# A change to a kernel

A Trainium2 kernel in raw Bass. Each change is traced through the code before it is run; then its result is given, and at the end why.

## The inputs

From the reference program:

~~~python
kernel_name = 'mk_adaln_d1_jaxref_r8_2598e1'
~~~

The reference program's inputs, by name, type and shape:

~~~text
L0_attn_x: float32 [16, 256, 256]
L0_attn_w0: float32 [2, 128, 128]
L0_attn_w1: float32 [2, 128, 128]
L0_attn_w2: float32 [2, 128, 128]
L0_attn_W_qkv: float32 [256, 768]
L0_attn_W_lr: float32 [256, 6]
L0_attn_b_lr: float32 [6]
L0_attn_W_proj: float32 [256, 256]
L0_attn_onorm_w: float32 [128]
L0_ffn_gate_w: float32 [64, 256]
L0_ffn_w_gate: float32 [64, 176, 256]
L0_ffn_w_up: float32 [64, 176, 256]
L0_ffn_w_down: float32 [64, 256, 176]
L0_ffn_sh_gate: float32 [352, 256]
L0_ffn_sh_up: float32 [352, 256]
L0_ffn_sh_down: float32 [256, 352]
L0_c: float32 [16, 256]
L0_wmod: float32 [256, 1536]
~~~

## The kernel

This version passes the check below. Parts that the changes do not touch are left out, as marked.

~~~python
from contextlib import ExitStack
import numpy as np
import concourse.bass as bass
from concourse import mybir
F32 = mybir.dt.float32
BF16 = mybir.dt.bfloat16
I32 = mybir.dt.int32
ACT = mybir.ActivationFunctionType
ALU = mybir.AluOpType
AX_X = mybir.AxisListType.X
P = 128
B, L, D = 16, 256, 256
H, HD = 2, 128
KD = D // P
N = B * L
UPB = L // P
# ... lines 17 to 21 left out
E, TOPK = 64, 6
F, FS = 176, 352
CAP = 2 * ((N * TOPK + E - 1) // E)
CT = CAP // P
TT = N // P
NT = -(-((N * TOPK + E * (P - 1)) // P) // P) * P
# ... lines 28 to 45 left out
class Sig:
    def __init__(self, sems, name, per, step=1, ahead=False):
        self.sem = sems.take(name)
# ... lines 49 to 51 left out
    def at(self, it, j):
        return (it * self.per + (self.off + j)) * self.step
    def before(self, it, j):
        return (it * self.per + (self.off - self.per + j)) * self.step
def pipelined(eng, its, order, stages):
    deep = max(lag for _, lag in order)
    def body(it):
        for s, lag in order:
            item = it - lag
            if s in stages and (not isinstance(item, int) or 0 <= item < its):
                stages[s](item)
    for it in range(deep):
        body(it)
    with eng.Fori(deep, its) as it:
        body(it)
    for it in range(its, its + deep):
        body(it)
def make_identity(nc, pool, ident, done, value=1.0):
    pool.memset(ident, 0.0).then_inc(done, 1)
    pool.wait_ge(done, 1)
    pool.affine_select(out=ident, in_=ident, compare_op=ALU.not_equal, fill=value, base=0,
                       pattern=[[-1, P]], channel_multiplier=1).then_inc(done, 1)
def phase_modulation(nc, T):
    with ExitStack() as ctx:
        sems = ctx.enter_context(PhaseSems(nc))
        def sb(name, shape, dt=F32):
            return ctx.enter_context(nc.sbuf_tensor("m_" + name, shape, dt))
# ... lines 79 to 111 left out
        def _(v):
# ... lines 113 to 118 left out
            step(v.tensor_scalar(ec[:, :], ec[:, :], 1.0, None, ALU.add))
# ... lines 120 to 125 left out
            step(v.tensor_scalar(scales, scales, 1.0, None, ALU.add))
# ... lines 127 to 130 left out
            step(v.tensor_scalar(sgn[:, :, :], sgn[:, :, :], 2.0, -1.0, ALU.mult, ALU.add))
            step(v.tensor_tensor(gates, sgn[:, :, :], mag[:, :, :], ALU.mult))
            v.drain().then_inc(dve_done, 1)
def phase_qkv(nc, T):
    STATS, NORMALISE, MODULATE, TURNH, QKV, SILU, NORM, TURNY = range(8)
    ORDER = ((STATS, 0), (QKV, 1), (NORM, 2), (NORMALISE, 0), (MODULATE, 0), (TURNY, 2), (SILU, 1), (TURNH, 0))
    with ExitStack() as ctx:
        sems = ctx.enter_context(PhaseSems(nc))
        def sb(name, shape, dt=F32):
            return ctx.enter_context(nc.sbuf_tensor("q_" + name, shape, dt))
        def ps(name, shape, dt=F32):
            return ctx.enter_context(nc.psum_tensor("q_" + name, shape, dt))
        def sig(name, per, step=1, ahead=False):
            return Sig(sems, "q_" + name, per, step, ahead)
        ident = sb("ident", [P, P])
# ... lines 146 to 166 left out
        psH = ps("psH", [P, UPB, KD, P])
        psQ = ps("psQ", [P, UPB, 1024])
        psT = ps("psT", [P, 1024])
# ... lines 170 to 202 left out
        def _(sp):
            def load(b):
                sp.dma_start(x[:, :, :], xv[bass.ds(b, 1), :, :, :].rearrange("b p u d -> (b p) u d")).then_inc(x_in.sem, 16)
                for j, dst in ((1, scale1), (0, shift)):
                    src = T["mod"][bass.ds(b, 1), j, :].broadcast_to([P, D])
# ... lines 208 to 220 left out
            def store(it):
                sp.wait_ge(out_t.sem, out_t.before(it, 2))
                sp.sem_inc(t_free.sem, 1)
                for u in range(UPB):
# ... lines 225 to 229 left out
                    sp.dma_start(T["kv"][bass.ds(row, P), :], y[:, u, D:3 * D]).then_inc(out_kv.sem, 16)
                    sp.dma_start(T["zlr"][bass.ds(row, P), :], zl[:, u, :]).then_inc(out_kv.sem, 16)
                for u in range(UPB):
# ... lines 233 to 235 left out
                    sp.dma_start(T["qkvT"][:, :, bass.ds(row, P)].rearrange("j d t -> d j t"),
# ... lines 237 to 239 left out
            pipelined(sp, B, ORDER, {TURNH: next_load, TURNY: store})
# ... lines 241 to 243 left out
        def _(pool):
            make_identity(nc, pool, ident[:, :], id_done)
# ... lines 246 to 251 left out
            def modulate(it):
# ... lines 253 to 257 left out
                pool.wait_ge(hps.sem, hps.before(it, 1))
                pool.tensor_tensor(hm[:, :, :], xn[:, :, :], shift[:, :].unsqueeze(1).broadcast_to([P, UPB, D]),
                                   ALU.add).then_inc(hd.sem, 1)
# ... lines 261 to 263 left out
            pipelined(pool, B, ORDER, {STATS: stats_root, MODULATE: modulate, NORM: norm_root})
        @block.tensor
        def _(pe):
# ... lines 267 to 271 left out
            def turn_h(it):
                pe.wait_ge(hd.sem, hd.at(it, 1))
                pe.wait_ge(hTd.sem, hTd.before(it, 1))
                for u in range(UPB):
                    for k in range(KD):
                        mm = pe.transpose(psH[:, u, k, :], hm[:, u, k * P:(k + 1) * P], ident[:, :])
                mm.then_inc(hps.sem, 1)
            def qkv(it):
                pe.wait_ge(hTd.sem, hTd.at(it, 1))
                for u in range(UPB):
                    pe.wait_ge(yd.sem, yd.before(it, u + 1))
                    pe.wait_ge(zd.sem, zd.before(it, u + 1))
# ... lines 284 to 289 left out
            def turn_y(it):
                for u in range(UPB):
                    pe.wait_ge(qkd.sem, qkd.at(it, u + 1))
                    pe.wait_ge(tTd.sem, tTd.before(it, 2) if u == 0 else tTd.at(it, 1))
                    for j in range(3 * H):
                        mm = pe.transpose(psT[:, j * P:(j + 1) * P], y[:, u, j * P:(j + 1) * P], ident[:, :])
                    mm.then_inc(tps.sem, 1)
            pipelined(pe, B, ORDER, {TURNH: turn_h, QKV: qkv, TURNY: turn_y})
        @block.scalar
        def _(act):
# ... lines 300 to 302 left out
            def evict_h(it):
                act.wait_ge(hps.sem, hps.at(it, 1))
                act.wait_ge(qps.sem, qps.before(it, 2))
                act.activation(hT[:, :, :, :].rearrange("p u k t -> p (u k t)"),
                               psH[:, :, :, :].rearrange("p u k t -> p (u k t)"), ACT.Copy).then_inc(hTd.sem, 1)
            def sigmoid(it):
                for u in range(UPB):
                    act.wait_ge(qps.sem, qps.at(it, u + 1))
                    act.wait_ge(yd.sem, yd.before(it, u + 1))
                    act.activation(ex[:, u, :], psQ[:, u, 0:768], ACT.Sigmoid).then_inc(exd.sem, 1)
            def square(it):
                for u in range(UPB):
                    act.wait_ge(yd.sem, yd.at(it, u + 1))
                    act.wait_ge(ssd.sem, ssd.before(it, u + 1))
                    act.activation(sq[:, u, :], y[:, u, 0:2 * D], ACT.Square).then_inc(sqd.sem, 1)
            def evict_y(it):
                act.wait_ge(t_free.sem, t_free.at(it, 1))
                for u in range(UPB):
                    act.wait_ge(tps.sem, tps.at(it, u + 1))
                    act.activation(tT[:, u, :, :].rearrange("p j t -> p (j t)"), psT[:, 0:3 * H * P], ACT.Copy).then_inc(tTd.sem, 1)
            pipelined(act, B, ORDER, {TURNH: evict_h, SILU: sigmoid, NORM: square, TURNY: evict_y})
        @block.vector
        def _(v):
# ... lines 326 to 329 left out
            def token_stats(it):
# ... lines 331 to 338 left out
                v.tensor_scalar(rstd[:, :], aggr[:, :, 1], 1e-5, None, ALU.add).then_inc(lv.sem, 1)
            def normalise(it):
                v.wait_ge(rs.sem, rs.at(it, 1))
                v.wait_ge(hps.sem, hps.before(it, 1))
# ... lines 343 to 345 left out
            def silu(it):
                v.wait_ge(y_free.sem, y_free.before(it, 1))
                for u in range(UPB):
                    v.wait_ge(exd.sem, exd.at(it, u + 1))
                    v.scalar_tensor_tensor(out=zl[:, u, :], in0=psQ[:, u, 768:768 + NLR], scalar=BASE_LR_INV,
                                           in1=blr[:, :], op0=ALU.add, op1=ALU.add).then_inc(zd.sem, 1)
                    v.tensor_tensor(y[:, u, :], psQ[:, u, 0:768], ex[:, u, :], ALU.mult).then_inc(yd.sem, 1)
            def sum_squares(it):
                for u in range(UPB):
                    v.wait_ge(sqd.sem, sqd.at(it, u + 1))
                    v.tensor_reduce(ssum[:, u, :], sq[:, u, :].rearrange("p (j d) -> p j d", d=HD),
                                    AX_X, ALU.add).then_inc(ssd.sem, 1)
            def norm_qk(it):
                v.wait_ge(nrd.sem, nrd.at(it, 1))
                v.tensor_scalar(nrm[:, :, :], nrm[:, :, :], 1e-5, None, ALU.add).then_inc(n1.sem, 1)
# ... lines 361 to 367 left out
            pipelined(v, B, ORDER, {STATS: token_stats, NORMALISE: normalise, SILU: silu, NORM: sum_squares,
                                    TURNY: norm_qk})
def phase_rates(nc, T):
    with ExitStack() as ctx:
        sems = ctx.enter_context(PhaseSems(nc))
        z, a, lr = (ctx.enter_context(nc.sbuf_tensor(n, [P, TT * NLR], F32)) for n in ("rz", "ra", "rl"))
# ... lines 374 to 383 left out
        def _(v):
# ... lines 385 to 388 left out
            v.scalar_tensor_tensor(out=lr[:, :], in0=z[:, :], scalar=0.0, in1=a[:, :],
                                   op0=ALU.max, op1=ALU.add).then_inc(s_lr, 1)
# ... lines 391 to 397 left out
PE_ORDER = (
# ... lines 399 to 402 left out
    ("back", 0, 1, 2, 1), ("grads_1", 0, 0), ("last", 1, 1, 1), ("grads_2", 0, 0), ("turn", 0, 0, 0, 1),
    ("grads_3", 0, 0), ("turn", 0, 0, 1, 0), ("last", 1, 1, 2), ("gram", 0, 0, 0), ("turn", 0, 0, 2, 1),
# ... lines 405 to 410 left out
    ("turn", 1, 0, 0, 1), ("grads_3", 1, 0), ("turn", 1, 0, 1, 0), ("last", 0, 0, 2), ("gram", 1, 0, 0),
    ("turn", 1, 0, 2, 1), ("row_sums", 1, 0), ("gram", 1, 0, 1), ("totals", 1, 0), ("read", 1, 1, 0),
# ... lines 413 to 444 left out
def phase_fast_weights(nc, T):
# ... lines 446 to 453 left out
    with ExitStack() as ctx:
        sems = ctx.enter_context(PhaseSems(nc))
        def sb(name, shape, dt=F32):
            return ctx.enter_context(nc.sbuf_tensor("f_" + name, shape, dt))
        def sig(name, per, step=1):
            return [Sig(sems, f"f_{name}{x}", per, step) for x in range(2)]
# ... lines 460 to 486 left out
        consts, preload, initn, firstsq, cleared, carrier = (sems.take("f_" + n) for n in (
            "consts", "preload", "initn", "firstsq", "cleared", "carrier"))
# ... lines 489 to 572 left out
        def _(pe):
# ... lines 574 to 629 left out
            def turn(x, it, m, b):
# ... lines 631 to 717 left out
            in_order(PE_ORDER, {
                "gate": gate, "hidden_back": hidden_back, "hidden_base": hidden_base, "grads_0": grads_0, "grads_1": grads_1, "grads_2": grads_2, "grads_3": grads_3, "turn": turn,
# ... lines 720 to 722 left out
        def _(act):
            def copy(dst, src, done, scale=1.0):
                act.activation(dst, src, ACT.Copy, scale=scale).then_inc(done.sem, 1)
# ... lines 726 to 765 left out
        def _(v):
# ... lines 767 to 772 left out
            for m in range(LOTS):
                v.tensor_reduce(wss[:, 0, m * Q:(m + 1) * Q], wsq[:, 0, m, :, :], AX_X, ALU.add).then_inc(initn, 1)
# ... lines 775 to 784 left out
            def slope(x, it):
                v.wait_ge(sgd[x].sem, sgd[x].at(it, 1))
                v.scalar_tensor_tensor(out=us[:, x, :], in0=prod[:, x, W0, 0:D], scalar=1.0, in1=sg[:, x, :],
                                       op0=ALU.add, op1=ALU.subtract).then_inc(usd[x].sem, 1)
# ... lines 789 to 819 left out
            def norms(x, it):
                v.wait_ge(n1[x].sem, n1[x].at(it, 1))
                v.tensor_scalar(nb[:, x, :], nb[:, x, :], 1e-7, None, ALU.add).then_inc(n2[x].sem, 1)
# ... lines 823 to 835 left out
            def update(x, it, m):
                v.wait_ge(t3p[x].sem, t3p[x].at(it, m + 1))
                v.tensor_tensor(WT[:, m, x, :, :], bank(x, m), weights(x, it)[1][m], ALU.add).then_inc(wud[x].sem, 1)
            def row_norms(x, it, m):
                v.wait_ge(wsqd[x].sem, wsqd[x].at(it, m + 1))
                v.tensor_reduce(wss[:, x, m * Q:(m + 1) * Q], wsq[:, x, m, :, :], AX_X, ALU.add).then_inc(wssd[x].sem, 1)
            def factors(x, it, m):
                cols = slice(m * Q, (m + 1) * Q)
                v.wait_ge(wn1[x].sem, wn1[x].at(it, m + 1))
                v.tensor_scalar(wnr[:, x, cols], wnr[:, x, cols], 1e-5, None, ALU.add).then_inc(wn2[x].sem, 1)
# ... lines 846 to 865 left out
        def _(pool):
            pool.memset(half[:, :], 0.5).then_inc(consts, 1)
            for n, (dst, value) in enumerate(((identb, 1.0), (identf, 1.0), (beta_i, BETA), (gamma_l, GAMMA_L))):
                pool.memset(dst[:, :], 0.0).then_inc(cleared, 1)
                pool.wait_ge(cleared, n + 1)
                pool.affine_select(out=dst[:, :], in_=dst[:, :], compare_op=ALU.not_equal, fill=value, base=0,
                                   pattern=[[-1, P]], channel_multiplier=1).then_inc(consts, 1)
            pool.memset(gamma_r[:, :, :], 0.0).then_inc(cleared, 1)
            pool.wait_ge(cleared, 5)
# ... lines 875 to 891 left out
def phase_project(nc, T):
    RMS, SCALE, TURNO, PROJ, STATS, NORMALISE, MODULATE, TURNH, LOGITS = range(9)
    ORDER = ((RMS, 0), (STATS, 1), (LOGITS, 2), (SCALE, 0), (TURNO, 0), (NORMALISE, 1), (MODULATE, 1),
             (PROJ, 0), (TURNH, 1))
    with ExitStack() as ctx:
        sems = ctx.enter_context(PhaseSems(nc))
        def sb(name, shape, dt=F32):
            return ctx.enter_context(nc.sbuf_tensor("p_" + name, shape, dt))
        def ps(name, shape, dt=F32):
            return ctx.enter_context(nc.psum_tensor("p_" + name, shape, dt))
        def sig(name, per, step=1, ahead=False):
            return Sig(sems, "p_" + name, per, step, ahead)
        ident = sb("ident", [P, P])
# ... lines 905 to 927 left out
        psA = ps("psA", [P, UPB, KD, P])
        psP = ps("psP", [P, UPB, D])
        psB = ps("psB", [P, UPB, KD, P])
        psL = ps("psL", [P, UPB, E])
        wload, id_done, consts, scaled, carrier = (sems.take("p_" + n) for n in (
            "wload", "ident", "consts", "scaled", "carrier"))
# ... lines 934 to 960 left out
        def rows(name, b):
            return T[name].rearrange("(b u p) n -> b p u n", b=B, p=P)[bass.ds(b, 1), :, :, :].rearrange("b p u n -> (b p) u n")
        @block.sync
        def _(sp):
            def load_o(b):
                sp.dma_start(o[:, :, :], rows("o", b)).then_inc(in_o.sem, 16)
            def load_attn(b):
                sp.dma_start(x[:, :, :], T["x"].rearrange("b (u p) d -> b p u d", p=P)[bass.ds(b, 1), :, :, :]
                             .rearrange("b p u d -> (b p) u d")).then_inc(in1.sem, 16)
                sp.dma_start(ga[:, :], T["mod"][bass.ds(b, 1), 2, :].broadcast_to([P, D])).then_inc(in1.sem, 16)
            def load_norm(b):
                for j, dst in ((4, scale1), (3, shift)):
                    sp.dma_start(dst[:, :], T["mod"][bass.ds(b, 1), j, :].broadcast_to([P, D])).then_inc(in2.sem, 16)
# ... lines 974 to 985 left out
            def attn_done(it):
                sp.wait_ge(out_x1.sem, out_x1.before(it, 1))
# ... lines 988 to 992 left out
            def norm_done(it):
                sp.wait_ge(out_h2.sem, out_h2.before(it, 1))
                sp.sem_inc(h2_free.sem, 1)
                sp.wait_ge(out_lg.sem, out_lg.before(it, 1))
# ... lines 997 to 1005 left out
            pipelined(sp, B, ORDER, {SCALE: o_done, PROJ: attn_done, MODULATE: norm_done, LOGITS: logits_done})
# ... lines 1007 to 1013 left out
        def _(pool):
            make_identity(nc, pool, ident[:, :], id_done)
# ... lines 1016 to 1020 left out
            def residual(it):
                pool.wait_ge(pgd.sem, pgd.at(it, 1))
                pool.wait_ge(x1_free.sem, x1_free.at(it, 1))
                pool.tensor_tensor(x1[:, :, :], pg[:, :, :], x[:, :, :], ALU.add).then_inc(x1d.sem, 1)
# ... lines 1025 to 1027 left out
            def modulate(it):
# ... lines 1029 to 1034 left out
                pool.wait_ge(htd.sem, htd.before(it, 1))
                pool.tensor_tensor(h2[:, :, :], xn[:, :, :], shift[:, :].unsqueeze(1).broadcast_to([P, UPB, D]),
                                   ALU.add).then_inc(hd.sem, 1)
            pipelined(pool, B, ORDER, {RMS: rms_root, STATS: stats_root, MODULATE: modulate, PROJ: residual})
        @block.tensor
        def _(pe):
# ... lines 1041 to 1045 left out
            def turn_o(it):
                pe.wait_ge(ond.sem, ond.at(it, 1))
                for u in range(UPB):
                    for k in range(KD):
                        mm = pe.transpose(psA[:, u, k, :], on[:, u, k * P:(k + 1) * P], ident[:, :])
# ... lines 1051 to 1057 left out
            def turn_h(it):
                pe.wait_ge(hd.sem, hd.at(it, 1))
                for u in range(UPB):
                    for k in range(KD):
                        mm = pe.transpose(psB[:, u, k, :], h2[:, u, k * P:(k + 1) * P], ident[:, :])
                mm.then_inc(htp.sem, 1)
            def logits(it):
                pe.wait_ge(htd.sem, htd.at(it, 1))
                pe.wait_ge(lgd.sem, lgd.before(it, 1))
# ... lines 1067 to 1070 left out
            pipelined(pe, B, ORDER, {TURNO: turn_o, PROJ: project, TURNH: turn_h, LOGITS: logits})
        @block.scalar
        def _(act):
            htd.prefill(act)
            act.preload_act_table_set(ACT_SET)
            def evict_o(it):
                act.wait_ge(otp.sem, otp.at(it, 1))
                act.activation(onT[:, :, :, :].rearrange("p u k t -> p (u k t)"),
                               psA[:, :, :, :].rearrange("p u k t -> p (u k t)"), ACT.Copy).then_inc(otd.sem, 1)
            def evict_h(it):
                act.wait_ge(htp.sem, htp.at(it, 1))
                act.wait_ge(lgp.sem, lgp.before(it, 1))
                act.activation(h2T[:, :, :, :].rearrange("p u k t -> p (u k t)"),
                               psB[:, :, :, :].rearrange("p u k t -> p (u k t)"), ACT.Copy).then_inc(htd.sem, 1)
            pipelined(act, B, ORDER, {TURNO: evict_o, TURNH: evict_h})
        @block.vector
        def _(v):
# ... lines 1088 to 1092 left out
            def rms(it):
# ... lines 1094 to 1096 left out
                v.tensor_reduce(oss[:, :], osq[:, :, :].rearrange("p u (h d) -> p (u h) d", d=HD), AX_X, ALU.add).then_inc(ossd.sem, 1)
                v.wait_ge(ossd.sem, ossd.at(it, 1))
                v.tensor_scalar(oss[:, :], oss[:, :], HD * 1e-5, None, ALU.add).then_inc(or1.sem, 1)
            def scale_o(it):
                v.wait_ge(or2.sem, or2.at(it, 1))
                v.wait_ge(otp.sem, otp.before(it, 1))
# ... lines 1103 to 1110 left out
            def token_stats(it):
# ... lines 1112 to 1119 left out
                v.tensor_scalar(rstd[:, :], aggr[:, :, 1], 1e-5, None, ALU.add).then_inc(rs1.sem, 1)
# ... lines 1121 to 1129 left out
            pipelined(v, B, ORDER, {RMS: rms, SCALE: scale_o, PROJ: gate_attn, STATS: token_stats,
                                    NORMALISE: normalise, LOGITS: evict_logits})
def phase_route(nc, T, dest, wk, slots, need, freed):
    EP = E + 2
    with ExitStack() as ctx:
        sems = ctx.enter_context(PhaseSems(nc))
        def sb(name, shape, dt=F32):
            return ctx.enter_context(nc.sbuf_tensor("t_" + name, shape, dt))
        lg = sb("lg", [P, TT, E])
        mx = sb("mx", [P, TT])
        p = sb("p", [P, TT, EP])
        rep = sb("rep", [P, TT, EP])
        top = sb("top", [P, TT, 8])
        tot = sb("tot", [P, TT])
        den = sb("den", [P, TT])
        M = sb("M", [P, TT, E])
        Mb = sb("Mb", [P, TT, E], BF16)
        Mc = sb("Mc", [P, TT, E], BF16)
        low = sb("low", [P, P], BF16)
        ones = sb("ones", [P, P], BF16)
        pos = sb("pos", [P, TT, E])
        ebase = sb("ebase", [P, E])
        wgt = sb("wgt", [P, TT, E])
        over = sb("over", [P, TT, E])
        key = sb("key", [P, TT, E])
        keys = sb("keys", [P, TT, 8])
        hit = sb("hit", [P, TT, E])
        wkf = sb("wkf", [P, TOPK, TT])
        tokid = sb("tokid", [P, TT])
# ... lines 1159 to 1161 left out
        tcol = sb("tcol", [P, NT // P])
        ended = sb("ended", [P, NT // P, E])
        texp = sb("texp", [P, NT // P])
        pad = sb("pad", [P, NT])
        tab = sb("tab", [P, NT // P, P])
        ident = sb("ident", [P, P])
        psC = ctx.enter_context(nc.psum_tensor("t_psC", [P, 4, 512], F32))
        psI = ctx.enter_context(nc.psum_tensor("t_psI", [P, NT], F32))
# ... lines 1170 to 1177 left out
        def _(sp):
# ... lines 1179 to 1181 left out
            sp.wait_ge(s_scat, 16 * TT * TOPK)
            sp.dma_start(tab[:, :, :], T["table"].rearrange("(c p n) a -> p c (n a)", c=NT // P, p=P)).then_inc(s_tab, 16)
            sp.wait_ge(s_tab, 16)
        @block.vector
        def _(v):
# ... lines 1187 to 1200 left out
            step(v.tensor_tensor(lg[:, :, :], lg[:, :, :], mx[:, :].unsqueeze(2).broadcast_to([P, TT, E]), ALU.subtract), "sub")
            v.wait_ge(s_exp, 1)
            step(v.tensor_reduce(tot[:, :], p[:, :, 0:E], AX_X, ALU.add))
            for t in range(TT):
                step(v.max(top[:, t, :], p[:, t, 0:E]))
            settle()
            step(v.memset(top[:, :, TOPK:8], -1.0))
            step(v.tensor_reduce(den[:, :], top[:, :, 0:TOPK], AX_X, ALU.add))
            settle()
            for t in range(TT):
                step(v.match_replace(rep[:, t, :], top[:, t, :], p[:, t, :], -2.0))
            step(v.scalar_tensor_tensor(out=den[:, :], in0=tot[:, :], scalar=1e-20, in1=den[:, :], op0=ALU.mult, op1=ALU.add))
# ... lines 1213 to 1219 left out
            step(v.tensor_tensor(wgt[:, :, :], wgt[:, :, :], den[:, :].unsqueeze(2).broadcast_to([P, TT, E]), ALU.mult))
            for t in range(1, TT):
                step(v.tensor_tensor(Mc[:, t, :], Mc[:, t - 1, :], Mb[:, t - 1, :], ALU.add))
# ... lines 1223 to 1229 left out
            for c in range(1, CT):
                settle()
                step(v.scalar_tensor_tensor(out=ntile[:, :], in0=cnt[:, :], scalar=float(c * P), in1=ntile[:, :],
                                            op0=ALU.is_gt, op1=ALU.add))
# ... lines 1234 to 1237 left out
            while reach < E:
                step(v.tensor_copy(end[:, 1 - a, 0:reach], end[:, a, 0:reach]))
                step(v.tensor_tensor(end[:, 1 - a, reach:], end[:, a, reach:], end[:, a, 0:E - reach], ALU.add))
# ... lines 1241 to 1244 left out
            step(v.tensor_scalar(freed[:, WRING:E], end[0:1, a, 0:E - WRING], float(TILES_AHEAD), None, ALU.add))
            v.wait_ge(s_pool, 2)
            for c in range(NT // P):
                step(v.tensor_scalar(ended[:, c, :], end[:, a, :], tcol[:, c:c + 1], None, ALU.is_le))
            settle()
            step(v.tensor_scalar(ebase[:, :], ebase[:, :], float(P), 1.0, ALU.mult, ALU.add))
            step(v.tensor_reduce(texp[:, :], ended[:, :, :], AX_X, ALU.add))
            settle()
            step(v.tensor_scalar(texp[:, :], texp[:, :], float(E - 1), 1.0, ALU.min, ALU.add), "texp")
            step(v.tensor_scalar(over[:, :, :], pos[:, :, :], float(CAP), BIG, ALU.is_ge, ALU.mult))
            step(v.tensor_tensor(key[:, :, :], pos[:, :, :], ebase[:, :].unsqueeze(1).broadcast_to([P, TT, E]), ALU.add))
            step(v.tensor_scalar(hit[:, :, :], pos[:, :, :], float(CAP), None, ALU.is_lt))
            settle()
            step(v.tensor_tensor(key[:, :, :], key[:, :, :], over[:, :, :], ALU.add))
# ... lines 1259 to 1262 left out
            for t in range(TT):
                step(v.max(keys[:, t, :], key[:, t, :]))
            settle()
            step(v.tensor_scalar(dest[:, :, :], keys[:, :, :], -1.0, None, ALU.add), "dest")
            for k in range(TOPK):
                step(v.tensor_tensor(hit[:, :, :], key[:, :, :], keys[:, :, k:k + 1].broadcast_to([P, TT, E]), ALU.is_equal))
# ... lines 1269 to 1271 left out
                step(v.tensor_reduce(wk[:, k, :], hit[:, :, :], AX_X, ALU.add))
# ... lines 1273 to 1276 left out
            step(v.tensor_copy(need[:, :], psE[0:1, P:P + NT]))
# ... lines 1278 to 1284 left out
        def _(pe):
# ... lines 1286 to 1291 left out
            pe.matmul(psE[:, 0:E], ones[:, :], Mb[:, TT - 1, :], start=True, stop=False)
            pe.matmul(psE[:, 0:E], ones[:, :], Mc[:, TT - 1, :], start=False, stop=True).then_inc(s_cnt, 1)
            pe.wait_ge(s_id, 2)
            pe.wait_ge(s_v, marks["texp"])
            for c in range(NT // P):
                mm = pe.matmul(psE[0:1, (c + 1) * P:(c + 2) * P], texp[:, c:c + 1], ident[:, :], start=True, stop=True)
            mm.then_inc(s_need, 1)
            pe.wait_ge(s_tab, 16)
            for c in range(NT // P):
                mm = pe.transpose(psI[:, c * P:(c + 1) * P], tab[:, c, :], ident[:, :])
            mm.then_inc(s_tp, 1)
        @block.gpsimd
        def _(pool):
            pool.memset(pad[:, :], float(2 * N)).then_inc(s_pool, 1)
            pool.iota(tcol[:, :], pattern=[[P, NT // P]], base=0, channel_multiplier=1,
                      allow_small_or_imprecise_dtypes=True).then_inc(s_pool, 1)
            pool.iota(tokid[:, :], pattern=[[P, TT]], base=0, channel_multiplier=1,
# ... lines 1309 to 1313 left out
            make_identity(nc, pool, ident[:, :], s_id)
            pool.wait_ge(s_pad, 16)
            pool.wait_ge(s_v, marks["dest"])
            for t in range(TT):
                for k in range(TOPK):
                    pool.indirect_dma_start(out=T["table"], out_offset=bass.IndirectOffsetOnAxis(dest[:, t, k:k + 1], 0),
                                            in_=tokid[:, t:t + 1], in_offset=None,
                                            bounds_check=NT * P - 1, oob_is_err=False).then_inc(s_scat, 16)
def phase_experts(nc, T, slots, need, freed):
    NB = WRING
    TI = 8
    FH = F // 2
    GB = 8
    OB = 4
    NI = NT // TI
    with ExitStack() as ctx:
        sems = ctx.enter_context(PhaseSems(nc))
        def sb(name, shape, dt=F32):
            return ctx.enter_context(nc.sbuf_tensor("e_" + name, shape, dt))
        def ps(name, shape, dt=F32):
            return ctx.enter_context(nc.psum_tensor("e_" + name, shape, dt))
        ident = sb("ident", [P, P])
# ... lines 1336 to 1338 left out
        idx = sb("idx", [P, TI], I32)
        zero = sb("zero", [P, TI // 2], I32)
# ... lines 1341 to 1344 left out
        eo = sb("eo", [P, OB, D])
        psX = ps("psX", [P, 2, 512])
        psGU = ps("psGU", [P, 2, 512])
        psH = ps("psH", [P, 2, 512])
        psD = ps("psD", [P, 2, 512])
        id_done, cleared, carrier, a_carrier, w_in, ready = (sems.take("e_" + n) for n in (
            "ident", "cleared", "carrier", "a_carrier", "w_in", "ready"))
        gi = [sems.take(f"e_gi{i}") for i in range(GB)]
        out = [sems.take(f"e_out{i}") for i in range(OB)]
        idxd = sems.take("e_idx")
        xp, xd, gup, sgd, h1, hd, hp, htd, dp, eod = (sems.take("e_" + n) for n in (
            "xp", "x", "gup", "sg", "h1", "h", "hp", "ht", "dp", "eo"))
        block = ctx.enter_context(nc.Block())
        eov = T["eo"].rearrange("(r p) n -> r p n", p=P)
        def thru(n):
            return TILES_AHEAD + 1 + n
        def steps(eng, step, after):
            for n in range(TI):
                step(n, n % TI)
            with eng.Fori(1, NI) as it:
                for j in range(TI):
                    step(it * TI + j, j)
            for n in range(NT, NT + after):
                step(n, n % TI)
        def real(n, lag):
            return not isinstance(n, int) or 0 <= n - lag < NT
        @block.sync
        def _(sp):
            with sp.Fori(0, E) as ex:
                sp.wait_ge(dp, sp.value_load(freed[0:1, bass.ds(ex, 1)], min_val=1, max_val=TILES_AHEAD + NT))
                sp.sem_inc(carrier, 1)
                buf = ex % NB
                for c, key in enumerate(("wgT", "wuT")):
                    sp.dma_start(wgu[:, bass.ds(buf, 1), :, c * F:(c + 1) * F].rearrange("p b k n -> p (b k) n"),
                                 T[key].rearrange("e (k p) n -> e p k n", p=P)
                                 [bass.ds(ex, 1), :, :, :].rearrange("e p k n -> (e p) k n")).then_inc(w_in, 16)
                sp.dma_start(wd[0:FH, bass.ds(buf, 1), :, :].rearrange("p b k n -> p (b k) n"),
                             T["wdT"].rearrange("e (k p) n -> e p k n", p=FH)
                             [bass.ds(ex, 1), :, :, :].rearrange("e p k n -> (e p) k n")).then_inc(w_in, 16)
# ... lines 1384 to 1386 left out
        def _(pool):
            make_identity(nc, pool, ident[:, :], id_done)
            pool.memset(zero[:, :], 0).then_inc(cleared, 1)
            for i in range(GB):
                pool.memset(xg[i][:, :], 0.0).then_inc(cleared, 1)
            pool.wait_ge(cleared, GB + 1)
            with pool.Fori(0, NI) as it:
                for j in range(TI):
                    n = it * TI + j
                    if j % 4 == 0:
                        pool.wait_ge(xp, thru(n - 5))
                        pool.tensor_tensor(idx[:, j:j + 4], slots[:, bass.ds(n, 4)], zero[:, :], ALU.add).then_inc(idxd, 1)
                        pool.wait_ge(idxd, it * 2 + (j // 4 + 1))
                    pool.wait_ge(xp, thru(n - GB))
                    pool.sem_inc(carrier, 1)
                    pool.indirect_dma_start(out=xg[j % GB][:, :], out_offset=None, in_=T["h2"],
                                            in_offset=bass.IndirectOffsetOnAxis(idx[:, j:j + 1], 0),
                                            bounds_check=N - 1, oob_is_err=False).then_inc(gi[j % GB], 16)
        @block.tensor
        def _(pe):
# ... lines 1407 to 1409 left out
            def turn_x(n, j):
                pe.wait_ge(gi[j % GB], (n - j) // TI * 16 + 16 if isinstance(n, int) else (n - j + TI) * (16 // TI))
                pe.wait_ge(xd, thru(n - 2))
                for k in range(KD):
                    mm = pe.transpose(psX[:, j % 2, k * P:(k + 1) * P], xg[j % GB][:, k * P:(k + 1) * P], ident[:, :])
                mm.then_inc(xp, 1)
            def expert_of(n):
                return pe.value_load(need[0:1, n:n + 1] if isinstance(n, int) else need[0:1, bass.ds(n, 1)],
                                     min_val=1, max_val=E)
            def gate_up(n, j):
# ... lines 1420 to 1423 left out
                for k in range(KD):
                    mm = pe.matmul(psGU[:, j % 2, 0:2 * F], xT[:, j % 2, k, :],
                                   wgu[:, bass.ds((e1 + (NB - 1)) % NB, 1), k, :].rearrange("p b n -> p (b n)"),
                                   start=(k == 0), stop=(k == KD - 1))
                mm.then_inc(gup, 1)
            def turn_h(n, j):
                pe.wait_ge(hd, thru(n))
                pe.wait_ge(htd, thru(n - 2))
                pe.transpose(psH[0:FH, j % 2, 0:P], hh[:, j % 2, 0:FH], ident[:, :])
                pe.transpose(psH[0:FH, j % 2, P:2 * P], hh[:, j % 2, FH:F], ident[:, :]).then_inc(hp, 1)
            def down(n, j):
                e1 = expert_of(n)
                pe.wait_ge(htd, thru(n))
                pe.wait_ge(eod, thru(n - 2))
                buf = bass.ds((e1 + (NB - 1)) % NB, 1)
                for k in range(2):
                    mm = pe.matmul(psD[:, j % 2, 0:D], hT[0:FH, j % 2, k, :],
                                   wd[0:FH, buf, k, :].rearrange("p b n -> p (b n)"), start=(k == 0), stop=(k == 1))
                mm.then_inc(dp, 1)
            def step(n, j):
                if real(n, 0):
                    turn_x(n, j)
                if real(n, 1):
                    gate_up(n - 1, (j - 1) % TI)
                if real(n, 2):
                    turn_h(n - 2, (j - 2) % TI)
                if real(n, 3):
                    down(n - 3, (j - 3) % TI)
            steps(pe, step, 3)
        @block.scalar
        def _(act):
# ... lines 1455 to 1461 left out
            def step(n, j):
                if real(n, 0):
                    act.wait_ge(xp, thru(n))
                    act.wait_ge(gup, thru(n - 2))
                    act.activation(xT[:, j % 2, :, :].rearrange("p k t -> p (k t)"), psX[:, j % 2, 0:KD * P],
                                   ACT.Copy).then_inc(xd, 1)
# ... lines 1468 to 1471 left out
                if real(n, 3):
# ... lines 1473 to 1475 left out
                    act.activation(eo[:, b % OB, :], psD[:, b % 2, 0:D], ACT.Copy).then_inc(eod, 1)
                if real(n, 4):
                    m, b = n - 4, (j - 4) % TI
                    act.wait_ge(eod, thru(m))
                    act.sem_inc(a_carrier, 1)
                    dst = eov[m, :, :] if isinstance(m, int) else eov[bass.ds(m, 1), :, :].rearrange("r p n -> (r p) n")
                    act.dma_start(dst, eo[:, b % OB, :]).then_inc(out[b % OB], 16)
            steps(act, step, 4)
            for b in range(OB):
                act.wait_ge(out[b], 16 * (NT // OB + 1))
        @block.vector
        def _(v):
            for s in (sgd, h1, hd, htd):
                v.sem_inc(s, TILES_AHEAD)
            def step(n, j):
                if real(n, 1):
                    m, b = n - 1, (j - 1) % 2
                    v.wait_ge(hp, thru(m))
                    v.wait_ge(dp, thru(m - 2))
                    v.tensor_copy(hT[0:FH, b, :, :].rearrange("p k t -> p (k t)"), psH[0:FH, b, 0:2 * P]).then_inc(htd, 1)
                if real(n, 0):
                    b = j % 2
                    v.wait_ge(sgd, thru(n))
                    v.tensor_tensor(sgm[:, b, :], psGU[:, b, 0:F], sgm[:, b, :], ALU.mult).then_inc(h1, 1)
                    v.wait_ge(h1, thru(n))
                    v.wait_ge(hp, thru(n - 2))
# ... lines 1502 to 1509 stand in the diff
        sems = ctx.enter_context(PhaseSems(nc))
        def sb(name, shape, dt=F32):
            return ctx.enter_context(nc.sbuf_tensor("c_" + name, shape, dt))
        def ps(name, shape, dt=F32):
            return ctx.enter_context(nc.psum_tensor("c_" + name, shape, dt))
        def sig(name, per, step=1, ahead=False):
            return Sig(sems, "c_" + name, per, step, ahead)
# ... lines 1517 to 1525 stand in the diff
        sgm = sb("sgm", [P, UPB, FS])
        hs = sb("hs", [P, UPB, FS])
        hsT = sb("hsT", [P, UPB, KS, P])
# ... lines 1529 to 1541 stand in the diff
        gup = sig("gup", 2, ahead=True)
        sgd = sig("sg", 2)
        h1d = sig("h1", 2)
        hsd = sig("hs", 2, ahead=True)
        hstp = sig("hstp", 2, ahead=True)
        hstd = sig("hst", 2, ahead=True)
        dp = sig("dp", 2, ahead=True)
        shd = sig("sh", 2, ahead=True)
        m1 = sig("m1", 2)
        yd = sig("y", 2)
        out = sig("out", 1, 16, ahead=True)
        y_free = sig("y_free", 1)
        block = ctx.enter_context(nc.Block())
        def rows(name, b):
            return T[name].rearrange("(b u p) n -> b p u n", b=B, p=P)[bass.ds(b, 1), :, :, :].rearrange("b p u n -> (b p) u n")
        @block.sync
        def _(sp):
            def load_h(b):
                sp.dma_start(h2[:, :, :], rows("h2", b)).then_inc(h_in.sem, 16)
            def load_x(b):
                sp.dma_start(x1[:, :, :], rows("x1", b)).then_inc(l_in.sem, 16)
                sp.dma_start(gb[:, :], T["mod"][bass.ds(b, 1), 5, :].broadcast_to([P, D])).then_inc(l_in.sem, 16)
            load_h(0)
            for dst, src in ((wsh[:, :, 0:FS], T["sgT"]), (wsh[:, :, FS:], T["suT"]), (wdn[:, 0:2, :], T["sdT"][0:2 * P, :])):
                sp.dma_start(dst, src.rearrange("(k p) n -> p k n", p=P)).then_inc(wload, 16)
            sp.dma_start(wdn[0:TAIL, 2, :], T["sdT"][2 * P:FS, :]).then_inc(wload, 16)
            load_x(0)
            out.prefill(sp)
            def turned(it):
                sp.wait_ge(htp.sem, htp.at(it, 1))
                sp.sem_inc(carrier, 1)
                load_h((it + 1) % B)
            def summed(it):
                sp.wait_ge(out.sem, out.before(it, 1))
                sp.sem_inc(y_free.sem, 1)
                sp.wait_ge(yd.sem, yd.at(it, 2))
                sp.sem_inc(carrier, 1)
                sp.dma_start(T["out"].rearrange("b (u p) d -> b p u d", p=P)[bass.ds(it, 1), :, :, :]
                             .rearrange("b p u d -> (b p) u d"), y[:, :, :]).then_inc(out.sem, 16)
                load_x((it + 1) % B)
            pipelined(sp, B, ORDER, {TURNH: turned, SUM: summed})
            sp.wait_ge(h_in.sem, h_in.at(B, 1))
            sp.wait_ge(l_in.sem, l_in.at(B, 2))
            sp.wait_ge(out.sem, out.at(B - 1, 1))
# ... lines 1586 to 1606 stand in the diff
            hstp.prefill(pe)
            dp.prefill(pe)
            pe.wait_ge(id_done, 2)
            pe.wait_ge(wload, 64)
            def turn_h(it):
                pe.wait_ge(h_in.sem, h_in.at(it, 1))
                for u in range(UPB):
                    for k in range(KD):
                        mm = pe.transpose(psA[:, u, k, :], h2[:, u, k * P:(k + 1) * P], ident[:, :])
                mm.then_inc(htp.sem, 1)
            def gate_up(it):
                pe.wait_ge(htd.sem, htd.at(it, 1))
                for u in range(UPB):
                    pe.wait_ge(hsd.sem, hsd.before(it, u + 1))
                    for k in range(KD):
                        pe.matmul(psG[:, u, 0:FS], h2T[:, u, k, :], wsh[:, k, 0:FS], start=(k == 0), stop=(k == KD - 1))
# ... lines 1623 to 1636 stand in the diff
                    for k in range(KS):
# ... lines 1638 to 1644 stand in the diff
            shd.prefill(act)
            act.preload_act_table_set(ACT_SET)
            def evict_h(it):
                act.wait_ge(htp.sem, htp.at(it, 1))
                act.wait_ge(gup.sem, gup.before(it, 2))
                act.activation(h2T[:, :, :, :].rearrange("p u k t -> p (u k t)"),
                               psA[:, :, :, :].rearrange("p u k t -> p (u k t)"), ACT.Copy).then_inc(htd.sem, 1)
            def sigmoid(it):
                for u in range(UPB):
                    act.wait_ge(gup.sem, gup.at(it, u + 1))
                    act.activation(sgm[:, u, :], psG[:, u, 0:FS], ACT.Sigmoid).then_inc(sgd.sem, 1)
            def evict_hidden(it):
# ... lines 1657 to 1670 stand in the diff
            for u in range(UPB):
                accd[u].prefill(v)
            def hidden(it):
                for u in range(UPB):
                    v.wait_ge(sgd.sem, sgd.at(it, u + 1))
                    v.tensor_tensor(sgm[:, u, :], psG[:, u, 0:FS], sgm[:, u, :], ALU.mult).then_inc(h1d.sem, 1)
                    v.wait_ge(h1d.sem, h1d.at(it, u + 1))
                    v.wait_ge(hstp.sem, hstp.before(it, u + 1))
                    v.tensor_tensor(hs[:, u, :], psU[:, u, 0:FS], sgm[:, u, :], ALU.mult).then_inc(hsd.sem, 1)
            def weigh(it):
# ... lines 1681 to 1699 stand in the diff
            "o": (N, D), "x1": (N, D), "h2": (N, D), "logits": (N, E),
            "table": (NT * P, 1), "eo": (NT * P, D)}
def program(nc, T):
    phase_modulation(nc, T)
    phase_qkv(nc, T)
    phase_rates(nc, T)
    phase_fast_weights(nc, T)
    phase_project(nc, T)
    with ExitStack() as ctx:
        dest = ctx.enter_context(nc.sbuf_tensor("dest", [P, TT, 8], I32))
        wk = ctx.enter_context(nc.sbuf_tensor("wk", [P, TOPK, TT], F32))
        slots = ctx.enter_context(nc.sbuf_tensor("slots", [P, NT], I32))
        need = ctx.enter_context(nc.sbuf_tensor("need", [1, NT], I32))
        freed = ctx.enter_context(nc.sbuf_tensor("freed", [1, E], I32))
        phase_route(nc, T, dest, wk, slots, need, freed)
        phase_experts(nc, T, slots, need, freed)
        phase_combine(nc, T, dest, wk)
_INS = [("x", "L0_attn_x", None), ("w0", "L0_attn_w0", None), ("w1", "L0_attn_w1", None), ("w2", "L0_attn_w2", None),
        ("w0T", "L0_attn_w0", (0, 2, 1)), ("w1T", "L0_attn_w1", (0, 2, 1)), ("w2T", "L0_attn_w2", (0, 2, 1)),
        ("wqkv", "L0_attn_W_qkv", None), ("wlr", "L0_attn_W_lr", None), ("blr", "L0_attn_b_lr", None),
        ("wproj", "L0_attn_W_proj", None), ("onorm", "L0_attn_onorm_w", None),
        ("gateT", "L0_ffn_gate_w", (1, 0)), ("wgT", "L0_ffn_w_gate", (0, 2, 1)), ("wuT", "L0_ffn_w_up", (0, 2, 1)),
        ("wdT", "L0_ffn_w_down", (0, 2, 1)), ("sgT", "L0_ffn_sh_gate", (1, 0)), ("suT", "L0_ffn_sh_up", (1, 0)),
# ... lines 1723 to 1741 left out
~~~

## The check

Each version is built for the chip and then run in the instruction-level simulator with its race detector on. The run must end, and the outputs must be finite and agree with the reference within bounds. A version can fail by a data race, a semaphore race, a deadlock, NaN or inf, wrong values, a read of memory that it has not written, or a refusal by the build. The simulator fills memory that was never written with NaN and refuses most reads of bytes that still belong to an earlier tile.

## Change 1, to the kernel above

~~~diff
--- before.py
+++ after.py
@@ -1502,8 +1502,9 @@
                     v.tensor_tensor(hh[:, b, :], psGU[:, b, F:2 * F], sgm[:, b, :], ALU.mult).then_inc(hd, 1)
             steps(v, step, 1)
 def phase_combine(nc, T, dest, wk):
-    TURNH, GATE, HIDDEN, DOWN, SHARED, SUM = range(6)
-    ORDER = ((SHARED, 2), (GATE, 1), (HIDDEN, 1), (TURNH, 0), (SUM, 2), (DOWN, 1))
+    TURNH, GATE, HIDDEN, TURNHS, DOWN, SHARED, SUM = range(7)
+    ORDER = ((DOWN, 3), (SHARED, 3), (TURNHS, 2), (SUM, 3), (GATE, 1), (HIDDEN, 1), (TURNH, 0))
+    GR = 4
     KS = 3
     TAIL = FS - 2 * P
     with ExitStack() as ctx:
@@ -1517,9 +1518,7 @@
         ident = sb("ident", [P, P])
         wsh = sb("wsh", [P, KD, 2 * FS])
         wdn = sb("wdn", [P, KS, D])
-        idx = sb("idx", [P, UPB, 8], I32)
-        zero = sb("zero", [P, 8], I32)
-        g = [sb(f"g{u}", [P, TOPK, D]) for u in range(UPB)]
+        g = [sb(f"g{i}", [P, TOPK, D]) for i in range(GR)]
         h2, x1, sh, acc, y = (sb(n, [P, UPB, D]) for n in ("h2", "x1", "sh", "acc", "y"))
         gb = sb("gb", [P, D])
         h2T = sb("h2T", [P, UPB, KD, P])
@@ -1529,13 +1528,12 @@
         psA = ps("psA", [P, UPB, KD, P])
         psG = ps("psG", [P, UPB, 512])
         psU = ps("psU", [P, UPB, 512])
-        psT = ps("psT", [P, 512])
-        psD = ps("psD", [P, UPB, 512])
+        psT = ps("psT", [P, UPB, 512])
+        psD = ps("psD", [P, UPB, D])
         cleared, carrier, wload, id_done = (sems.take("c_" + n) for n in ("cleared", "carrier", "wload", "ident"))
         h_in = sig("h_in", 1, 16)
         l_in = sig("in", 2, 16)
-        idxd = sig("idx", UPB)
-        gi = [sig(f"gi{u}", TOPK, 16) for u in range(UPB)]
+        gi = [sig(f"gi{i}", TOPK, 16) for i in range(GR)]
         accd = [sig(f"acc{u}", TOPK, ahead=True) for u in range(UPB)]
         htp = sig("htp", 1)
         htd = sig("ht", 1)
@@ -1586,21 +1584,18 @@
         @block.gpsimd
         def _(pool):
             make_identity(nc, pool, ident[:, :], id_done)
-            pool.memset(zero[:, :], 0).then_inc(cleared, 1)
-            for u in range(UPB):
-                pool.memset(g[u][:, :, :], 0.0).then_inc(cleared, 1)
-            pool.wait_ge(cleared, UPB + 1)
-            with pool.Fori(0, B) as it:
-                for u in range(UPB):
-                    pool.wait_ge(accd[u].sem, accd[u].before(it, TOPK))
-                    pool.tensor_tensor(idx[:, u, :], dest[:, bass.ds(it * UPB + u, 1), :].rearrange("p a b -> p (a b)"),
-                                       zero[:, :], ALU.add).then_inc(idxd.sem, 1)
-                    pool.wait_ge(idxd.sem, idxd.at(it, u + 1))
+            for i in range(GR):
+                pool.memset(g[i][:, :, :], 0.0).then_inc(cleared, 1)
+            pool.wait_ge(cleared, GR)
+            for t in range(TT):
+                u, ring = t % UPB, t % GR
+                if t >= GR:
+                    pool.wait_ge(accd[u].sem, accd[u].at((t - GR) // UPB, TOPK))
                     pool.sem_inc(carrier, 1)
-                    for k in range(TOPK):
-                        pool.indirect_dma_start(out=g[u][:, k, :], out_offset=None, in_=T["eo"],
-                                                in_offset=bass.IndirectOffsetOnAxis(idx[:, u, k:k + 1], 0),
-                                                bounds_check=NT * P - 1, oob_is_err=False).then_inc(gi[u].sem, 16)
+                for k in range(TOPK):
+                    pool.indirect_dma_start(out=g[ring][:, k, :], out_offset=None, in_=T["eo"],
+                                            in_offset=bass.IndirectOffsetOnAxis(dest[:, t, k:k + 1], 0),
+                                            bounds_check=NT * P - 1, oob_is_err=False).then_inc(gi[ring].sem, 16)
         @block.tensor
         def _(pe):
             gup.prefill(pe)
@@ -1623,14 +1618,15 @@
                     for k in range(KD):
                         mm = pe.matmul(psU[:, u, 0:FS], h2T[:, u, k, :], wsh[:, k, FS:], start=(k == 0), stop=(k == KD - 1))
                     mm.then_inc(gup.sem, 1)
-            def down(it):
+            def turn_hidden(it):
                 for u in range(UPB):
                     pe.wait_ge(hsd.sem, hsd.at(it, u + 1))
-                    pe.wait_ge(hstd.sem, hstd.before(it, 2) if u == 0 else hstd.at(it, 1))
+                    pe.wait_ge(hstd.sem, hstd.before(it, u + 1))
                     for k in range(KS):
                         n = P if k < 2 else TAIL
-                        mm = pe.transpose(psT[0:n, k * P:(k + 1) * P], hs[:, u, k * P:k * P + n], ident[:, :])
+                        mm = pe.transpose(psT[0:n, u, k * P:(k + 1) * P], hs[:, u, k * P:k * P + n], ident[:, :])
                     mm.then_inc(hstp.sem, 1)
+            def down(it):
                 for u in range(UPB):
                     pe.wait_ge(hstd.sem, hstd.at(it, u + 1))
                     pe.wait_ge(shd.sem, shd.before(it, u + 1))
@@ -1638,7 +1634,7 @@
                         n = P if k < 2 else TAIL
                         mm = pe.matmul(psD[:, u, 0:D], hsT[0:n, u, k, :], wdn[0:n, k, :], start=(k == 0), stop=(k == KS - 1))
                     mm.then_inc(dp.sem, 1)
-            pipelined(pe, B, ORDER, {TURNH: turn_h, GATE: gate_up, DOWN: down})
+            pipelined(pe, B, ORDER, {TURNH: turn_h, GATE: gate_up, TURNHS: turn_hidden, DOWN: down})
         @block.scalar
         def _(act):
             hstd.prefill(act)
@@ -1657,14 +1653,14 @@
                 for u in range(UPB):
                     act.wait_ge(hstp.sem, hstp.at(it, u + 1))
                     act.wait_ge(dp.sem, dp.before(it, u + 1))
-                    act.activation(hsT[:, u, 0:2, :].rearrange("p k t -> p (k t)"), psT[:, 0:2 * P], ACT.Copy)
-                    act.activation(hsT[0:TAIL, u, 2, :], psT[0:TAIL, 2 * P:3 * P], ACT.Copy).then_inc(hstd.sem, 1)
+                    act.activation(hsT[:, u, 0:2, :].rearrange("p k t -> p (k t)"), psT[:, u, 0:2 * P], ACT.Copy)
+                    act.activation(hsT[0:TAIL, u, 2, :], psT[0:TAIL, u, 2 * P:3 * P], ACT.Copy).then_inc(hstd.sem, 1)
             def evict_shared(it):
                 for u in range(UPB):
                     act.wait_ge(dp.sem, dp.at(it, u + 1))
                     act.wait_ge(accd[u].sem, accd[u].before(it, 1))
                     act.activation(sh[:, u, :], psD[:, u, 0:D], ACT.Copy).then_inc(shd.sem, 1)
-            pipelined(act, B, ORDER, {TURNH: evict_h, HIDDEN: sigmoid, DOWN: evict_hidden, SHARED: evict_shared})
+            pipelined(act, B, ORDER, {TURNH: evict_h, HIDDEN: sigmoid, TURNHS: evict_hidden, SHARED: evict_shared})
         @block.vector
         def _(v):
             hsd.prefill(v)
@@ -1681,19 +1677,24 @@
                 v.wait_ge(l_in.sem, l_in.at(it, 2))
                 v.wait_ge(y_free.sem, y_free.at(it, 1))
                 for u in range(UPB):
-                    v.wait_ge(gi[u].sem, gi[u].at(it, TOPK))
+                    ring, turn = (it * UPB + u) % GR, (it * UPB + u) // GR
+                    v.wait_ge(gi[ring].sem, gi[ring].at(turn, TOPK))
                     v.wait_ge(shd.sem, shd.at(it, u + 1))
                     for k in range(TOPK):
                         if k:
                             v.wait_ge(accd[u].sem, accd[u].at(it, k))
-                        v.scalar_tensor_tensor(out=acc[:, u, :], in0=g[u][:, k, :], scalar=wk[:, k, bass.ds(it * UPB + u, 1)],
+                        v.scalar_tensor_tensor(out=acc[:, u, :], in0=g[ring][:, k, :], scalar=wk[:, k, it * UPB + u:it * UPB + u + 1],
                                                in1=(acc if k else sh)[:, u, :],
                                                op0=ALU.mult, op1=ALU.add).then_inc(accd[u].sem, 1)
                     v.wait_ge(accd[u].sem, accd[u].at(it, TOPK))
                     v.tensor_tensor(acc[:, u, :], acc[:, u, :], gb[:, :], ALU.mult).then_inc(m1.sem, 1)
                     v.wait_ge(m1.sem, m1.at(it, u + 1))
                     v.tensor_tensor(y[:, u, :], acc[:, u, :], x1[:, u, :], ALU.add).then_inc(yd.sem, 1)
-            pipelined(v, B, ORDER, {HIDDEN: hidden, SUM: weigh})
+            for it in range(B + 3):
+                if it >= 3:
+                    weigh(it - 3)
+                if 1 <= it <= B:
+                    hidden(it - 1)
 SCRATCH_KIND = "Internal"
 def scratch_shapes():
     return {"mod": (B, 6, D), "kv": (N, 2 * D), "lr": (N, NLR), "zlr": (N, NLR), "qkvT": (3 * H, HD, N),
~~~

### Trace

1. Hunks, all in `phase_combine`.
- `ORDER` gains `TURNHS` at lag 2; `DOWN`, `SHARED`, `SUM` move to lag 3; `GR = 4`.
- `idx` and `zero` go; `g` becomes 4 tiles of [P, 6, 256].
- `psT` becomes [P, 2, 512], `psD` [P, 2, 256]; `idxd` goes; `gi` has 4 signals.
- Pool: unrolled loop over t = 0..31, offsets read straight from `dest`, ring `t % 4`, a wait on `accd`.
- PE: `down` splits into `turn_hidden` and `down`; new `hstd` wait.
- ACT: `evict_hidden` reads `psT[:, u, ...]` and runs at `TURNHS`.
- DVE: `weigh` uses `g[ring]` and `gi[ring]`; a Python loop replaces `pipelined`.

2. PSUM space, fp32, 2 KiB per bank. `psA` is 2·2·128·4 = 2048 B, 1 bank. `psG`, `psU` and `psT` take 2 banks each. `psD` is 2·256·4 = 2048 B, 1 bank. The total is 8 of 8, equal to the old 1+2+2+1+2, so it fits. `psD[:, 0, :]` is bytes 0..1023 and `psD[:, 1, :]` is bytes 1024..2047 of one bank. SBUF grows by about 2·6144 B, which is small.

3. Semaphore values. For `ahead=True` signals, `before(0, j)` must be met by the prefill, so `off` is taken as `per`; the lines setting it are left out. Then `dp.at(it, j)` = 2·it + 2 + j means item `it`, tile j−1 done, and `before(it, j)` = 2·it + j means the same tile of item it−1.

4. Order per trip i.
- PE: `down(i-3)`, `turn_hidden(i-2)`, `gate_up(i-1)`, `turn_h(i)`.
- ACT: `evict_shared(i-3)`, `evict_hidden(i-2)`, `sigmoid(i-1)`, `evict_h(i)`.
- DVE: `weigh(i-3)`, `hidden(i-1)`.
- SP: `summed(i-3)`, `turned(i)`.

5. Is there a cycle? At trip 8, `down(5)` needs `evict_hidden(5)` and `evict_shared(4)`, both trip 7. `turn_hidden(6)` needs `hidden(6)` and `evict_hidden(5)`, both trip 7. `gate_up(7)` needs `evict_h(7)` and `hidden(6)`, trip 7. `evict_shared(5)` needs `down(5)` and `weigh(4)`. `evict_hidden(6)` needs `turn_hidden(6)` and `down(5)`. `hidden(7)` needs `sigmoid(7)` and `hstp.before(7, u+1)`, which is `turn_hidden(6)`; neither depends on `hidden(7)`. `weigh(5)` needs `evict_shared(5)`, first on ACT in the trip. `summed(5)` raises `y_free` before waiting on `yd`. The DVE loop runs it = 0..18: `weigh` 0..15, `hidden` 0..15. No cycle is found.

6. `psD`: who writes and reads the bank? PE in `down`, per u:
`pe.wait_ge(hstd.sem, hstd.at(it, u + 1))`, `pe.wait_ge(shd.sem, shd.before(it, u + 1))`, three matmuls into `psD[:, u, 0:D]`, `then_inc(dp.sem, 1)`.
ACT in `evict_shared`, per u: `act.wait_ge(dp.sem, dp.at(it, u + 1))`, a wait on `accd[u]`, then `act.activation(sh[:, u, :], psD[:, u, 0:D], ACT.Copy)`.

7. Item 0, trip 3. PE u = 0 waits hstd ≥ 3 and shd ≥ 1; shd is prefilled to 2. It writes bytes 0..1023 and `dp` goes 2 → 3. ACT u = 0 waits dp ≥ 3 and accd[0] ≥ 1 (prefilled), then reads bytes 0..1023. PE u = 1 waits hstd ≥ 4, reached in trip 2, and shd ≥ `before(0, 2)` = 2, already met. Does anything hold the u = 1 matmuls until the u = 0 copy ends? That copy raises shd to 3, and PE asks only for 2. Does anything hold the copy until the u = 1 matmuls end? That would be dp ≥ 4, and ACT asks for 3. So PE writes bytes 1024..2047 while ACT may read bytes 0..1023, on all 128 partitions of one bank. The Trainium skill, page "PSUM — Partial Sum Buffer", states that two engines on one bank × quadrant at once collide even at disjoint columns, and that guards go by bank, not address. This pair is an unordered bank conflict.

8. Is it confined to the first item? At item 7, PE u = 1 waits shd ≥ 16, the last copy of item 6, while ACT's u = 0 copy of item 7 is the increment to 17. A second pair exists: PE u = 0 of item 7 waits shd ≥ 15 only, while ACT's u = 1 copy of item 6 is the increment to 16. `hstd.at(7, 1)` comes from `evict_hidden(7)`, which follows that copy in ACT's queue, but no completion wait links them, so it is ordered by issue alone. The first pair repeats through item 15 (shd ≥ 32 against 33). In the old layout [P, UPB, 512] each u had its own bank, and these per-u waits sufficed.

9. Written-bits in the shared bank. `start=(k == 0)` for u = 1 clears bits over the bank, not data, by the same page. The u = 0 group has issued all three matmuls by then, and matmuls complete in program order on TensorE, so neither sum is cut. Values survive if the accesses do not collide.

10. `psT`. Each u is 2048 B, a bank of its own; columns reach 3·128 = 384 ≤ 512, and `TAIL` = 96 partitions. `hstd.before(it, u + 1)` is the previous item's read of that bank, and `hstp.at(it, u + 1)` guards the new read. `hsT[:, u]` is overwritten only after `dp.before(it, u + 1)`. `hs[:, u]` is rewritten by `hidden(it)` after `hstp.before(it, u + 1)`. All closed.

11. `psA`, with no wait of its own in `turn_h`: `turn_h(i)` follows `gate_up(i-1)`, which waits `htd.at(i-1, 1)`, the read of `psA` for item i−1. The new `ORDER` keeps `GATE` ahead of `TURNH`. `sgm[:, u]`: `sigmoid(it)` waits `gup.at`, and `gate_up` waited `hsd.before(it, u + 1)`, the last reader.

12. Gather ring. Four memsets raise `cleared` to 4, and Pool waits for 4. At t = 4: u = 0, ring 0, wait `accd[0].at(0, 6)` = 12, the sixth read of `g[0]` for t = 0. At t = 31: u = 1, ring 3, `accd[1].at(13, 6)`, tile 27, ring 3. DVE for tile 31 waits `gi[3].at(7, 6)` = 48·16 = 768, and ring 3 gets 8·6·16 = 768. Can a later fill meet an earlier `gi` wait? The next fill of a ring waits for `accd` from the `weigh` that already passed that wait, so no.

13. Removed block: the `idx` copy with its `idxd` wait and the `zero` memset; nothing else reads them. `dest[:, t, k:k + 1]` is I32 in SBUF, written by DVE in `phase_route` (step "dest"), the same operand form the scatter uses. Ordering across phases lies in `PhaseSems` and `Block`, which are left out. `wk[:, k, ...]` is now a static [P, 1] fp32 slice, written there too.

14. `sh[:, u]`: `accd[u].before(it, 1)` is the k = 0 read by `weigh(it-1)`. `x1` and `gb` reload after `yd.at(it, 2)`. Both hold.

15. Weighing. Space fits, counts match, and no wait cycle appears. The one fault is in steps 7 and 8: the u = 1 matmuls and the u = 0 copy share the single `psD` bank with no semaphore between them, on every item and independent of data. It is first met at item 0 in trip 3. The remaining doubt is whether the detector judges by bank or only by bytes, since the byte ranges are disjoint. The check lists bank conflicts among races, so the forecast is a failure by data race on `psD`.

Verdict before the run: it fails with a data race (chance of passing: 17 in 100).

### Result

The version failed with a data race.

~~~text
PsumBankConflict: PSUM bank conflict (core 0): Activation READ(c_psD) and the earlier PE WRITE(c_psD) both use PSUM bank 7, partitions 0-31, and nothing orders them: the earlier instruction is PE instruction #8220 and engine Activation is only synchronized with PE instructions through #8217.
Prior Instruction I-18010 :  PE Matmult out=[dt.float32@c_psD_set+256:[[512, 128], [1, 256]]] in=[dt.float32@c_wdn_set+512:[[768, 96], [1, 256]], dt.float32@c_hsT_set+640:[[768, 96], [1, 128]]] start_tensor_calc=False stop_tensor_calc=True tile_size=(128, 128) tile_position=(0, 0)  update:S[c_dp]++1
Current Instruction I-18171 : ACT Activation wait:S[c_acc0]>=R[Activation_tmp_18168] out=[dt.float32@c_sh_set:[[512, 128], [1, 256]]] in=[dt.float32@c_psD_set:[[512, 128], [1, 256]], 0, 1, 0] func=ActivationFunctionType.Copy  update:S[c_sh]++1
~~~

## Trying a fix

Step 7 found it: PE #8220 is the k = 2 matmul at `c_psD_set+256`, u = 1; ACT's u = 0 copy is synchronized only through #8217. Step 8's reverse pair needs closing too. PSUM is full, so psD keeps its bank and waits must cover both halves.

~~~diff
--- before.py
+++ after.py
@@ -1630,5 +1630,5 @@
                 for u in range(UPB):
                     pe.wait_ge(hstd.sem, hstd.at(it, u + 1))
-                    pe.wait_ge(shd.sem, shd.before(it, u + 1))
+                    pe.wait_ge(shd.sem, shd.before(it, UPB))
                     for k in range(KS):
                         n = P if k < 2 else TAIL
@@ -1658,5 +1658,5 @@
             def evict_shared(it):
                 for u in range(UPB):
-                    act.wait_ge(dp.sem, dp.at(it, u + 1))
+                    act.wait_ge(dp.sem, dp.at(it, UPB))
                     act.wait_ge(accd[u].sem, accd[u].before(it, 1))
                     act.activation(sh[:, u, :], psD[:, u, 0:D], ACT.Copy).then_inc(shd.sem, 1)
~~~

ACT reads psD only after both tiles' matmuls, and PE writes it only after both copies of the previous item, so each direction is ordered. The second group's start clears bits, not the finished first sum. No new cycle appears: `down` needs `evict_hidden` of its own item and `evict_shared` of the item before, both from the earlier trip. Totals stay as they were. The remaining risk is a hidden fault in the gather ring. Chance of passing: 88 in 100.

The patched version passed the check.

The pass confirms that the fault lay in psD's shared bank. The two hunks were not tested apart, and nothing ran on a chip. The patch cures the fault through the ACT wait; it gives up the u = 0 copy overlapping the u = 1 matmuls. "Step 8's reverse pair needs closing too" is false: `hstd.at(it, 1)` already ordered that pair, so the PE hunk is redundant. Having the u = 1 matmuls wait `shd.at(it, 1)` was another place.

## Why change 1 failed

The deciding rule is in the Trainium skill, page "PSUM — Partial Sum Buffer": two engines on one bank × quadrant must be ordered even at disjoint columns. That page reports a `PSUM_COLLISION` error and wrong reads, so an overlap would harm a chip too (not run). Before the change `psD` was `[P, UPB, 512]`, one bank per u, so waits that follow each u by itself were enough.

The trace in hindsight. Step 7 decided it, on the one-bank total of step 2. Two statements of the trace are false. Step 15 says that the check lists bank conflicts among races, but the printed check names only a data race and a semaphore race. Step 8 counts a second unordered pair, but `evict_hidden(it)` raises `hstd.at(it, 1)` after the u = 1 copy of the previous item in ACT's in-order queue. The message counts synchronization as through an instruction, which covers the earlier ones. The patched version relies on the same rule, since the first activation of `evict_hidden` carries no increment. The values in steps 7, 8 and 12 rest on `off` = `per`, which step 3 assumed from left-out lines; step 13 leaves cross-phase ordering to left-out code. The failing run settles the doubt of step 15: disjoint bytes in one bank do not excuse a missing order. The message does not print the item, so "item 0 in trip 3" is likely, not confirmed. The pass does not test the second pair of step 8, since the PE hunk was not left out in any run. The gather ring, the risk that the forecast named, showed no fault.

To carry over. When a change shrinks a PSUM tensor so that slices indexed by `u` come to share one 2 KiB bank, recheck every per-slice wait: where two different engines touch any slices of that bank in the same 32-partition quadrant, their accesses must be ordered, whether they are reads or writes.
